# Cross-attention, a head-wise attention and a quantised gated MLP

A Trainium2 kernel in raw Bass, and a series of changes to it. Each change is traced through the code, then its result is given.

The kernel is written as five engine programs in one block, ordered against one another by named semaphores and their counts. The sync engine loads weights for eight head groups into two alternating slots; the tensor engine forms queries, keys, scores, values and outputs, the scalar engine copies PSUM to SBUF and takes exponentials, the vector engine reduces and normalises, and GpSimd adds the mask. A flag read from the mask chooses whether the low keys take part. After the groups, a second attention runs over 32 heads of width 16, and a gated MLP runs on weights that arrive as six float pieces. Each piece gets a channel maximum, a scale, a scaling pass and a rounding into `gate_q`, `up_q` or `down_q`, shared among GpSimd, the vector engine and the scalar engine.

## The inputs

The reference program's inputs, by name, type and shape:

~~~text
x: float32 [2, 32, 512]
ctx_4096: float32 [2, 512, 512]
fside_Bx32xSxS2_0: float32 [2, 32, 32, 512]
mask_BxSxS2_bk0: bool [2, 32, 512]
L0_xattn_Wq: float32 [512, 4096]
L0_xattn_Wk: float32 [512, 4096]
L0_xattn_Wv: float32 [512, 4096]
L0_xattn_Wo: float32 [4096, 512]
L0_attn_wq: float32 [512, 512]
L0_attn_bq: float32 [512]
L0_attn_wk: float32 [512, 512]
L0_attn_bk: float32 [512]
L0_attn_wv: float32 [512, 512]
L0_attn_bv: float32 [512]
L0_attn_wl: float32 [512, 512]
L0_attn_bl: float32 [512]
L0_ffn_w_gate: float32 [1376, 512]
L0_ffn_w_up: float32 [1376, 512]
L0_ffn_w_down: float32 [512, 1376]
~~~

## The kernel

This version passes the check below. Parts that the changes do not touch are left out, as marked.

~~~python
import concourse.bass as bass
from concourse import mybir
from contextlib import ExitStack
FP32 = mybir.dt.float32
BF16 = mybir.dt.bfloat16
INT32 = mybir.dt.int32
UINT8 = mybir.dt.uint8
ALU = mybir.AluOpType
ACT = mybir.ActivationFunctionType
AX = mybir.AxisListType
ABSMAX = bass.bass_isa.ReduceOp.absmax
MAX = bass.bass_isa.ReduceOp.max
P = 128
B, S, D = 2, 32, 512
KEYS = 512
ROWS = B * S
DH = 128
HG = 4
GROUPS = 32 // HG
DC = D // P
KC = KEYS // P
LOW = KEYS - P
NH, HD = 32, 16
INTER = 1376
HI = INTER // 2
IC = -(-HI // P)
ITAIL = HI - (IC - 1) * P
H_CUT = IC // 2 * P
HALF_D = D // 2
EPS = 1e-5
BIG = 1e30
RNE = 1.5 * 2.0 ** 23
QMAX = 127.0
RSQRT_SEED = float(0x5F3759DF - 2 ** 31)
def perceiver_layer(nc, x, wq, wk, wv, wo, ctx, fside, mask, awq, awk, awv, abq, abk, abv,
                    wgate, wup, wdown, wdown_tail, consts, out):
    stack = ExitStack()
    with stack:
        def sb(name, shape, dt=FP32):
            return stack.enter_context(nc.sbuf_tensor(name, shape, dt))
        def ps(name, shape, dt=FP32):
            return stack.enter_context(nc.psum_tensor(name, shape, dt))
        def sem(name):
            return stack.enter_context(nc.semaphore(name))
        def sems(name, n=2):
            return [sem(f"{name}{i}") for i in range(n)]
# ... lines 47 to 80 left out
        CW = -(-HI // 32) * 32
# ... lines 82 to 119 left out
        biased, max_ready, exp_done, inv_ready, scale_ready, probs_ready = (
            sems(n) for n in ("biased", "max_ready", "exp_done", "inv_ready", "scale_ready", "probs_ready"))
        live_ready, live_reduced, live_flag = sem("live_ready"), sem("live_reduced"), sem("live_flag")
        chan_max_ready, chan_all_ready, piece_done, tail_zeroed = (
            sem(n) for n in ("chan_max_ready", "chan_all_ready", "piece_done", "tail_zeroed"))
        inv_filled, scaled_on_pool, scaled_on_dve, scale_step = (
            sem(n) for n in ("inv_filled", "scaled_on_pool", "scaled_on_dve", "scale_step"))
        dve_step, act_step = sem("dve_step"), sem("act_step")
        scales_copied, last_max_ready = sem("scales_copied"), sem("last_max_ready")
        xn_ready, q_scale_ready = sem("xn_ready"), sem("q_scale_ready")
        ident_bf_ready = sem("ident_bf_ready")
        t = {}
        ctx_flat = ctx_sb[:, :, :, :].rearrange("p b c d -> p (b c d)")
        ctxT_flat = ctxT_sb[:, :, :, :].rearrange("p b c d -> p (b c d)")
        w_half = k_nat[:, :, :].rearrange("p j d -> p (j d)")[:, 0:D]
# ... lines 135 to 141 left out
        k_flip = ctx_flat[:, 2048:3072].rearrange("p (h r) -> p h r", r=32)
        q_flip = ctx_flat[:, 3072:4096].rearrange("p (h r) -> p h r", r=32)
        k_diag = ctxT_flat[:, 0:2048].rearrange("p (i q t) -> p i q t", i=16, q=4)
        VW = HD + 1
        v_diag = ctxT_flat[:, 2048:2048 + 16 * 4 * VW].rearrange("p (n c e) -> p n c e", n=16, c=4)
        ctx_pad = ctxT_flat[:, 3200:3712].rearrange("p (d r) -> p d r", d=HD)
        v_nat = p_T[1][:, :, :].rearrange("p c m -> p (c m)")
        v_flip = pvf[:, 0:512].rearrange("p (d r) -> p d r", r=32)
        e_sb = pvf[:, 512:1024].rearrange("p (n t) -> p n t", t=32)
        e_flip = prob[0][:, 0, :].rearrange("p (n h) -> p n h", h=32)
        ctx_nat = prob[0][:, 1, :].rearrange("p (d h) -> p d h", h=32)
        x2 = prob[1][:, 0, :]
        xn3 = prob[1][:, 1, :]
        part_max = [prob[0][:, i, 0:HALF_D] for i in range(2)]
        head_max = sb("head_max", [P, 16])
        head_inv = sb("head_inv", [P, 16])
        tok = sb("tok", [P, 12])
        g_act, u_act = wq_sb[1][:, 0:HI], wq_sb[1][:, HI:2 * HI]
        sig, h_act = wk_sb[1][:, 0:HI], wk_sb[1][:, HI:2 * HI]
        xq_bf = wq_sb[1][:, 2 * HI:2 * HI + D // 2].bitcast(BF16)
        at = 2 * HI + D // 2
# ... lines 163 to 166 left out
        T = {}
        for n in ("half_copied x1_ready x1_copied xn2_ready hT_ready hT_copied hTv_ready hTv_copied k_ready q_ready "
# ... lines 169 to 172 left out
            T[n] = sem("t_" + n)
        def k_T_halves(bank):
            dst = k_T[:, :, 2 * bank:2 * bank + 2, :].rearrange("p b c (h q) -> p b (c h) q", q=S)
            return dst, ps_k[:, bank, :].rearrange("p (x b q) -> p b x q", b=B, q=S)
        def piece_parts(n):
            if n < 4:
                return [stage[n % 2][:, 0:DC * HI].rearrange("p (c o) -> p c o", c=DC)]
            if n == 4:
                return [stage[0][:, :].rearrange("p (c o) -> p c o", c=2 * IC)]
            return [buf[1][:, 0:IC * HALF_D].rearrange("p (c o) -> p c o", c=IC) for buf in (wv_sb, wo_sb)]
        def piece_scaling(eng, n, done):
            for w in piece_parts(n):
                inv = chan_max[n % 2][:, 0:w.shape[2]][:, None, :].broadcast_to([P, w.shape[1], w.shape[2]])
                eng.tensor_tensor(out=w, in0=w, in1=inv, op=ALU.mult).then_inc(done, 1)
        def scale_rows(n):
            rows, width = slice(ROWS * (n % 2), ROWS * (n % 2) + ROWS), HI if n < 4 else HALF_D
            return (gate_s, up_s, down_s)[n // 2][rows, :], chan_all[n % 2][rows, 0:width]
        def piece_integers(n):
            h = n % 2
            if n < 4:
                return [(gate_q, up_q)[n // 2][:, :, h * HI:(h + 1) * HI]]
            dst = down_q[:, :, :, h * HALF_D:(h + 1) * HALF_D]
            return [dst.rearrange("p h c o -> p (h c) o")] if n == 4 else [dst[:, i] for i in range(2)]
        def tail_rows(n):
            parts = piece_parts(n)
            if n == 4:
                return [parts[0][:, IC - 1, :], parts[0][:, 2 * IC - 1, :]]
            return [w[:, IC - 1, :] for w in parts]
        def hq_ps(c, c1=None):
            bank = ps_qo[:, :] if c < H_CUT // P else ps_s[:, 1, :]
            v = bank[:, 0:H_CUT // 2].bitcast(BF16).rearrange("p (c m) -> p c m", m=P)
            at = c % (H_CUT // P)
            return v[:, at, :] if c1 is None else v[:, at:at + c1 - c, :]
        def pv_of(b):
            dst = pv[:, :, :, b * S:(b + 1) * S].rearrange("p c h q -> p (c h) q")
            return dst, ps_v[:, b, :].rearrange("p (x q) -> p x q", q=S)
        block = stack.enter_context(nc.Block())
        def low_kept(eng):
            eng.wait_ge(live_flag, 1)
            return eng.value_load(live_int[0:1, 0:1], min_val=0, max_val=1)
        def either(eng, flag, part):
            with eng.If(flag):
                part(0)
            with eng.Else():
                part(LOW)
        def pieces_of(eng, i, part):
            for turn in range(3):
                with eng.If(i == turn):
                    part(2 * turn)
        @block.sync
        def _(sp):
            def group_of(w, g):
                return w[bass.ds(g, 1)].rearrange("o p n -> (o p) n")
            def load(dst, src, arrived):
                sp.dma_start(dst, src).then_inc(arrived, 16)
            def load_next_side(g, slot, k0):
                for b in range(B):
                    sp.wait_ge(p_T_ready[b], g)
                load_side(g + 1, slot, k0)
            def load_front(g, slot, between=lambda: None):
                sp.wait_ge(q_nat_ready, g + 1)
                load(wq_sb[slot][:, :], group_of(wq, g + 2), wq_in[slot])
                between()
                for j in range(2):
                    sp.wait_ge(k_nat_ready[j], g + 1)
                load(wk_sb[slot][:, :], group_of(wk, g + 2), wk_in[slot])
            def load_side(g, slot, k0, k1=KEYS, arrived=None):
                src = group_of(fside, g).rearrange("p (b k) -> p b k", b=B)
                load(prob[slot][:, :, k0:k1], src[:, :, k0:k1], arrived or fside_in[slot])
            def load_back(g, slot):
                sp.wait_ge(o_nat_ready, g)
                load(wv_sb[slot][:, :], group_of(wv, g + 1), wv_in[slot])
                sp.wait_ge(out_added, g)
                load(wo_sb[slot][:, :], group_of(wo, g + 1), wo_in[slot])
            def load_piece(n, part=None):
# ... lines 248 to 251 left out
                if 2 <= n < 5:
                    sp.wait_ge(piece_done, n - 1)
                if n < 4:
                    load(stage[s][:, 0:DC * HI], (wgate, wup)[n // 2][n % 2], stage_in[s])
# ... lines 256 to 291 left out
                    def second_piece():
                        with sp.If(i == 0):
                            load_piece(1)
# ... lines 295 to 304 left out
            either(sp, kept, loads)
            sp.wait_ge(q_nat_ready, GROUPS - 1)
            load(wq_sb[0][:, :], awk, wq_in[0])
            for j in range(2):
                sp.wait_ge(k_nat_ready[j], GROUPS - 1)
            load(wk_sb[0][:, :], awq, wk_in[0])
            load_piece(4)
            load_piece(5, 0)
            sp.wait_ge(out_added, GROUPS - 1)
            for i, a in enumerate((abk, abq, abv)):
                load(bias_bc[i], a.partition_broadcast(P), bias_in)
            sp.wait_ge(o_nat_ready, GROUPS - 1)
            load(wv_sb[0][:, :], awv, wv_in[0])
            load_piece(5, 1)
# ... lines 319 to 324 left out
        def _(pool):
# ... lines 326 to 329 left out
            nc.gpsimd.tensor_copy(live_int[:, :], live_all[:, :]).then_inc(live_flag, 1)
            nc.gpsimd.tensor_scalar(maskadd[:, :, :], mask_u8[:, :, :], -1.0, BIG, ALU.add, ALU.mult).then_inc(maskadd_ready, 1)
            kept = low_kept(pool)
            pool.wait_ge(maskadd_ready, 1)
            def side(g, slot, turn, k0, first=False):
                pool.wait_ge(fside_in[slot], 16 * (turn + 1))
                if first and k0 < LOW:
                    pool.wait_ge(side_low_in, 16)
                p = prob[slot][:, :, k0:KEYS]
                nc.gpsimd.tensor_tensor(out=p, in0=p, in1=maskadd[:, :, k0:KEYS], op=ALU.add).then_inc(side_ready, 1)
            def zero_tail(n):
                pool.wait_ge(piece_done, 3)
                for rows in tail_rows(n):
                    nc.gpsimd.memset(rows, 0.0).then_inc(tail_zeroed, 1)
            def zero_last_tail(part):
                pool.wait_ge((o_nat_ready, out_added)[part], GROUPS)
                nc.gpsimd.memset(tail_rows(5)[part], 0.0).then_inc(tail_zeroed, 1)
            def channel_max(n):
                w = HI if n < 4 else HALF_D
                pool.wait_ge(chan_max_ready, n + 1)
                nc.gpsimd.partition_all_reduce(chan_all[n % 2][:, 0:w], chan_max[n % 2][:, 0:w], P, ABSMAX)\
                    .then_inc(chan_all_ready, 1)
            def divide(n):
                pool.wait_ge(inv_filled, n + 1)
                piece_scaling(nc.gpsimd, n, scaled_on_pool)
# ... lines 355 to 371 left out
            channel_max(3)
            pool.wait_ge(pv_ready[1], GROUPS)
            pool.wait_ge(chan_all_ready, 4)
            zero_last_tail(0)
# ... lines 376 to 378 left out
            for c in range(4):
                nc.gpsimd.memset(v_diag[32 * c:32 * c + 32, :, c, HD:VW], 1.0).then_inc(T["pads_zeroed"], 1)
            pool.wait_ge(T["pads_zeroed"], 6)
            zero_last_tail(1)
            divide(3)
            channel_max(4)
            pool.wait_ge(scales_copied, 1)
            channel_max(5)
            divide(4)
            divide(5)
        @block.scalar
        def _(act):
            act.dma_start(const_sb[:, :, :], consts).then_inc(const_in, 16)
            for h in range(2, HG):
                act.dma_start(mask_u8[h * S:(h + 1) * S, :, :], mask).then_inc(mask_in, 16)
            def copy(dst, src):
                return nc.scalar.activation(dst, src, ACT.Copy)
            act.wait_ge(const_in, 16)
            copy(ident_bf[:, :], ident).then_inc(ident_bf_ready, 1)
            act.wait_ge(xT_ready, 1)
            copy(xT[:, :, :], ps_qo[:, 0:DC * ROWS].rearrange("p (c r) -> p c r", c=DC)).then_inc(qo_emptied, 1)
            def copy_context_T(n):
                c = KC - 1 - n
                for b in range(B):
                    act.wait_ge(ctxT_ready[b], n + 1)
                    copy(ctxT_sb[:, b, :, c * P:(c + 1) * P], ps_s[:, b, :].rearrange("p (m k) -> p m k", m=DC))\
                        .then_inc(ctxT_copied[b], 1)
            def exponentials(g, slot, k0):
                for b in range(B):
                    act.wait_ge(max_ready[b], g + 1)
                    p = prob[slot][:, b, k0:KEYS]
                    nc.scalar.activation(p, p, ACT.Exp, bias=row_negmax[:, b:b + 1],
                                         accum_out=row_sum[:, b:b + 1]).then_inc(exp_done[b], 1)
            def copy_q(g):
                act.wait_ge(q_nat_ready, g + 1)
                nc.scalar.activation(q_nat[:, :], ps_qo[:, 0:2 * DH], ACT.Copy, scale=q_scale[:, :]).then_inc(q_nat_copied, 1)
            def copy_q_T(g):
                act.wait_ge(q_T_ready, g + 1)
                copy(q_T[:, :, :].rearrange("p j r -> p (j r)"), ps_qo[:, 0:2 * P]).then_inc(q_T_copied, 1)
            def copy_k(g):
                for j in range(2):
                    act.wait_ge(k_nat_ready[j], g + 1)
                    copy(k_nat[:, j, :], ps_k[:, j, :]).then_inc(k_nat_copied[j], 1)
            def copy_k_T(g):
                for j in range(2):
                    act.wait_ge(k_T_ready[j], g + 1)
                    copy(*k_T_halves(j)).then_inc(k_T_copied[j], 1)
            def step(g, slot, k0, front=True, following=True):
                c0 = k0 // P
                for b in range(B):
                    act.wait_ge(p_T_ready[b], g)
                    copy(p_T[b][:, c0:KC, :].rearrange("p c m -> p (c m)"), ps_s[:, b, k0:KEYS]).then_inc(p_T_copied[b], 1)
                if front:
                    copy_q_T(g)
                for b in range(B):
                    act.wait_ge(pv_ready[b], g)
                    copy(*pv_of(b)).then_inc(pv_copied[b], 1)
                if front:
                    copy_k(g)
                    copy_k_T(g)
                act.wait_ge(o_nat_ready, g)
                copy(o_nat[:, :], ps_qo[:, 0:2 * DH]).then_inc(o_nat_copied, 1)
                act.wait_ge(o_T_ready, g)
                copy(o_T[:, :, :].rearrange("p j r -> p (j r)"), ps_qo[:, 0:2 * P]).then_inc(qo_emptied, 1)
                if front:
                    exponentials(g, slot, k0)
                if following:
                    copy_q(g + 1)
# ... lines 447 to 453 left out
            def main(k0):
                for n in range(1, KC - k0 // P):
                    copy_context_T(n)
                exponentials(0, 0, k0)
                copy_q(1)
                with act.Fori(0, GROUPS // 2 - 1) as i:
                    step(2 * i + 1, 1, k0)
                    step(2 * i + 2, 0, k0)
                step(GROUPS - 1, 1, k0, following=False)
                step(GROUPS, None, k0, front=False, following=False)
            either(act, kept, main)
            def copy_scales(n):
                act.wait_ge(scale_step, 3 * n + 1)
                copy(*scale_rows(n)).then_inc(scales_copied, 1)
            def round_piece(n):
                act.wait_ge(scaled_on_pool, 2)
                for w, dst in zip(piece_parts(n), piece_integers(n)):
                    act_steps[0] += 1
                    nc.scalar.activation(w, w, ACT.Copy, bias=RNE).then_inc(act_step, 1)
                    act.wait_ge(act_step, act_steps[0])
                    last = nc.scalar.activation(dst, w, ACT.Copy, bias=-RNE)
                last.then_inc(piece_done, 1)
            act_steps = [0]
            act.wait_ge(out_added, GROUPS)
            copy(w_half, ps_out[:, :]).then_inc(T["half_copied"], 1)
            act.wait_ge(T["hT_ready"], 1)
            copy(hT[:, :, :], ps_v[:, 0, :].rearrange("p (c m) -> p c m", c=DC)).then_inc(T["hT_copied"], 1)
            act.wait_ge(T["h_scale_ready"], 1)
            nc.scalar.activation(xn2n, xn2, ACT.Copy, scale=h_scale[:, :]).then_inc(T["xn2n_ready"], 1)
            act.wait_ge(T["x1_ready"], 1)
            act.wait_ge(T["xn2_ready"], 1)
            copy(x1, ps_s[:, 0, :]).then_inc(T["x1_copied"], 1)
            act.wait_ge(T["hTv_ready"], 1)
            copy(hT_v[:, :, :], ps_out[:, :].rearrange("p (c m) -> p c m", c=DC)).then_inc(T["hTv_copied"], 1)
# ... lines 488 to 492 left out
            act.wait_ge(T["shifted"], 1)
            nc.scalar.activation(e_sb, e_sb, ACT.Exp, scale=HD ** -0.5).then_inc(T["head_exp"], 1)
            act.wait_ge(T["v_flipped"], 1)
            for c in (2, 3):
                copy(v_diag[32 * c:32 * c + 32, :, c, 0:HD],
                     v_flip[32 * c:32 * c + 32, :, 0:16].rearrange("p d n -> p n d")).then_inc(T["v_diag_ready"], 1)
            copy_scales(4)
            round_piece(3)
            copy_scales(5)
            act.wait_ge(T["xqT_ready"], 1)
            copy(xq_T[:, :, :].rearrange("p c (q i) -> p c q i", i=16),
                 ps_s[:, 1, 0:256].bitcast(BF16).rearrange("p (c q r) -> p c q r", c=DC, q=4)[:, :, :, 0:16])\
                .then_inc(T["xqT_copied"], 1)
            act.wait_ge(T["tok_perm"], 1)
            copy(x2_tok[:, :], ps_out[:, 0:HALF_D]).then_inc(T["x2_tok_copied"], 1)
            for n in range(2):
                at = slice(n * HI // 2, (n + 1) * HI // 2)
                act.wait_ge(T["gate_scaled"], n + 1)
                nc.scalar.activation(sig[:, at], g_act[:, at], ACT.Silu).then_inc(T["sig_ready"], 1)
            act.wait_ge(T["hqT_ready"], 1)
            copy(h_T[:, 0:H_CUT // P, :], hq_ps(0, H_CUT // P)).then_inc(T["hqT_copied"], 1)
        @block.vector
        def _(dve):
            v = nc.vector
            count = [0]
            def link(ins):
                count[0] += 1
                ins.then_inc(dve_step, 1)
                dve.wait_ge(dve_step, count[0])
            def centre(dst, src):
                link(v.bn_stats(ln_stats[:, :], src))
                link(v.bn_aggr(ln_mv[:, :], ln_stats[:, :]))
                return v.tensor_scalar(dst, src, ln_mv[:, 0:1], None, ALU.subtract)
# ... lines 526 to 537 left out
            def piece_max(n):
                s = n % 2
                dve.wait_ge(stage_in[s], 16 * (n // 2 + 1) if n < 4 else 16 * 6)
                w = piece_parts(n)[0]
                v.tensor_reduce(chan_max[s][:, 0:w.shape[2]], w.rearrange("p c o -> p o c"), AX.X, ALU.max,
                                apply_absolute_value=True).then_inc(chan_max_ready, 1)
            def last_piece_max(part):
                dve.wait_ge(last_piece_in[part], 32)
                return v.tensor_reduce(part_max[part], piece_parts(5)[part].rearrange("p c o -> p o c"), AX.X, ALU.max,
                                       apply_absolute_value=True)
            def piece_scale(n):
                s, h = n % 2, n % 2
                width = HI if n < 4 else HALF_D
                blocks = CW if n < 4 else HALF_D
                allmax = chan_all[s][:, 0:width]
                dve.wait_ge(chan_all_ready, n + 1)
                v.tensor_scalar(allmax, allmax, 1.0 / QMAX, 1e-8, ALU.mult, ALU.max).then_inc(scale_step, 1)
                dve.wait_ge(scale_step, 3 * n + 1)
                if n < 3:
                    v.tensor_copy(*scale_rows(n))
                flip = chan_max[s][:, 0:blocks]
                v.transpose(flip, chan_all[s][:, 0:blocks]).then_inc(scale_step, 1)
                dve.wait_ge(scale_step, 3 * n + 2)
                inv = chan_inv[:, 0:blocks // 32, None]
                v.reciprocal(inv, flip.rearrange("p (j k) -> p j k", k=32)[:, :, 0:1]).then_inc(scale_step, 1)
                dve.wait_ge(scale_step, 3 * n + 3)
                v.transpose(flip.rearrange("p (j k) -> p j k", k=32), inv.broadcast_to([P, blocks // 32, 32]))\
                    .then_inc(inv_filled, 1)
            def piece_divide(n):
                dve.wait_ge(inv_filled, n + 1)
                piece_scaling(v, n, scaled_on_dve)
            def piece_round(n):
                if n % 2 == 0 and n < 4:
                    dve.wait_ge(scaled_on_dve, n // 2 + 1)
                else:
                    dve.wait_ge(scaled_on_pool, {1: 1, 4: 3, 5: 5}[n])
                if n == 4:
                    dve.wait_ge(piece_done, 4)
                for dst, w in zip(piece_integers(n), piece_parts(n)):
                    last = v.tensor_scalar(dst, w, RNE, RNE, ALU.add, ALU.subtract)
                last.then_inc(piece_done, 1)
            def softmax(g, slot, k0):
                dve.wait_ge(side_ready, g + 1)
                for b in range(B):
                    p = prob[slot][:, b, k0:KEYS]
                    dve.wait_ge(scores_ready[b], g + 1)
                    v.scalar_tensor_tensor(out=p, in0=ps_s[:, b, k0:KEYS], scalar=DH ** -0.5, in1=p,
                                           op0=ALU.mult, op1=ALU.add).then_inc(biased[b], 1)
                    dve.wait_ge(biased[b], g + 1)
                    v.tensor_reduce(row_negmax[:, b:b + 1], p, AX.X, ALU.max, negate=True).then_inc(max_ready[b], 1)
                for b in range(B):
                    p = prob[slot][:, b, k0:KEYS]
# ... lines 590 to 597 left out
            dve.wait_ge(mask_in, 16 * HG)
            v.tensor_reduce(live[:, :], mask_u8[:, :, 0:LOW], AX.XY, ALU.max).then_inc(live_ready, 1)
            dve.wait_ge(x_in, 16 * 2)
            centre(xn, x_sb).then_inc(xn_ready, 1)
# ... lines 602 to 605 left out
            def finish(n):
                piece_scale(n)
                if n % 2 == 0:
                    piece_divide(n)
                    piece_round(n)
# ... lines 611 to 631 left out
            dve.wait_ge(T["x1_ready"], 1)
            centre(xn2, ps_s[:, 0, :]).then_inc(T["xn2_ready"], 1)
            inverse_deviation(h_scale[:, :]).then_inc(T["h_scale_ready"], 1)
            piece_max(4)
            last_piece_max(0).then_inc(last_max_ready, 1)
            def biased_heads(dst, src, bias):
                return v.scalar_tensor_tensor(out=dst[:, :, 0:HD], in0=src.rearrange("p (h d) -> p h d", d=HD),
                                              scalar=h_scale[:, :], in1=bias.rearrange("p (h d) -> p h d", d=HD),
                                              op0=ALU.mult, op1=ALU.add)
            dve.wait_ge(bias_in, 48)
            dve.wait_ge(T["pads_zeroed"], 6)
            dve.wait_ge(T["k_ready"], 1)
            dve.wait_ge(T["h_scale_ready"], 1)
            link(biased_heads(k_pad, ps_k[:, 0, :], bias_bc[0]))
            v.transpose(k_flip.rearrange("p h r -> p (h r)"), k_pad.rearrange("p h e -> p (h e)")).then_inc(T["k_flipped"], 1)
            piece_scale(4)
            dve.wait_ge(T["q_ready"], 1)
            link(biased_heads(q_pad, ps_k[:, 1, :], bias_bc[1]))
            v.transpose(q_flip.rearrange("p h r -> p (h r)"), q_pad.rearrange("p h e -> p (h e)")).then_inc(T["q_flipped"], 1)
            last_piece_max(1).then_inc(last_max_ready, 1)
            dve.wait_ge(T["head_scores"], 1)
            sc = ps_s[:, 1, :].rearrange("p (n t) -> p n t", t=32)
            link(v.tensor_reduce(head_max[:, :], sc, AX.X, ALU.max))
            v.tensor_tensor(out=e_sb, in0=sc, in1=head_max[:, :, None].broadcast_to([P, 16, 32]),
                            op=ALU.subtract).then_inc(T["shifted"], 1)
            dve.wait_ge(scaled_on_pool, 2)
            dve.wait_ge(last_max_ready, 2)
            v.tensor_tensor(out=chan_max[1][:, 0:HALF_D], in0=part_max[0], in1=part_max[1], op=ALU.max)\
                .then_inc(chan_max_ready, 1)
            dve.wait_ge(T["v_ready"], 1)
            link(v.tensor_tensor(out=v_nat, in0=ps_v[:, 0, :], in1=bias_bc[2], op=ALU.add))
            v.transpose(v_flip, v_nat.rearrange("p (t d) -> p d t", d=HD)).then_inc(T["v_flipped"], 1)
            dve.wait_ge(T["head_exp"], 1)
            v.transpose(e_flip.rearrange("p n h -> p (n h)"), e_sb.rearrange("p n t -> p (n t)")).then_inc(T["e_flipped"], 1)
            dve.wait_ge(T["v_flipped"], 1)
            for c in (0, 1):
                v.tensor_copy(v_diag[32 * c:32 * c + 32, :, c, 0:HD],
                              v_flip[32 * c:32 * c + 32, :, 0:16].rearrange("p d n -> p n d")).then_inc(T["v_diag_ready"], 1)
            piece_scale(5)
            dve.wait_ge(T["ctx_ready"], 1)
            cx = ps_qo[:, 0:16 * VW].rearrange("p (n e) -> p n e", e=VW)
            link(v.reciprocal(head_inv[:, :, None], cx[:, :, HD:VW]))
            link(v.tensor_tensor(out=ctx_pad[:, :, 0:16].rearrange("p d n -> p n d"), in0=cx[:, :, 0:HD],
                                 in1=head_inv[:, :, None].broadcast_to([P, 16, HD]), op=ALU.mult))
            link(v.transpose(ctx_nat.rearrange("p d h -> p (d h)"), ctx_pad.rearrange("p d r -> p (d r)")))
            dve.wait_ge(T["x1_copied"], 1)
# ... lines 678 to 683 left out
            link(v.tensor_scalar(sx, amax, f_scale, 1.0 / QMAX, ALU.mult, ALU.mult))
            link(v.tensor_scalar(sx, sx, 1e-8, None, ALU.max))
            link(v.reciprocal(inv, sx))
            v.tensor_copy(tok[:, 3:4], sx).then_inc(T["sx_ready"], 1)
            link(v.tensor_tensor(out=q_step, in0=f_scale, in1=inv, op=ALU.mult))
            link(v.tensor_scalar(xn3, xn3, q_step, RNE, ALU.mult, ALU.add))
            v.tensor_scalar(xq_bf, xn3, RNE, None, ALU.subtract).then_inc(T["xq_ready"], 1)
            piece_round(4)
            dve.wait_ge(T["tok_perm"], 1)
            dve.wait_ge(T["x2_tok_copied"], 1)
            link(v.tensor_copy(tok[:, 4:5], ps_out[:, HALF_D:HALF_D + 1]))
            piece_round(5)
            HQ = HI // 2
            for n in range(2):
                dve.wait_ge(T["gate_ready"], n + 1)
                at = slice(n * HQ, (n + 1) * HQ)
                v.scalar_tensor_tensor(out=g_act[:, at], in0=ps_k[:, n, 0:HQ], scalar=tok[:, 4:5], in1=gate_s[:, at],
                                       op0=ALU.mult, op1=ALU.mult).then_inc(T["gate_scaled"], 1)
            for n in range(2):
                at = slice(n * HQ, (n + 1) * HQ)
                dve.wait_ge(T["sig_ready"], n + 1)
                link(v.tensor_tensor(out=u_act[:, at], in0=sig[:, at], in1=up_s[:, at], op=ALU.mult))
                dve.wait_ge(T["up_ready"], n + 1)
                link(v.scalar_tensor_tensor(out=h_act[:, at], in0=ps_v[:, n, 0:HQ], scalar=tok[:, 4:5], in1=u_act[:, at],
                                            op0=ALU.mult, op1=ALU.mult))
            hm, hs, hinv = tok[:, 5:6], tok[:, 6:7], tok[:, 7:8]
            v.tensor_reduce(hm, h_act, AX.X, ALU.max, apply_absolute_value=True).then_inc(T["h_max_ready"], 1)
            dve.wait_ge(T["h_swapped"], 1)
            link(v.tensor_tensor(out=hs, in0=ps_s[:, 0, 0:1], in1=hm, op=ALU.max))
            link(v.tensor_scalar(hs, hs, 1.0 / QMAX, 1e-8, ALU.mult, ALU.max))
            link(v.reciprocal(hinv, hs))
            parts = (slice(0, H_CUT), slice(H_CUT, HI))
            for at in parts:
                v.tensor_scalar(h_act[:, at], h_act[:, at], hinv, RNE, ALU.mult, ALU.add).then_inc(T["h_stepped"], 1)
            for n, at in enumerate(parts):
                dve.wait_ge(T["h_stepped"], n + 1)
                v.tensor_scalar(h_bf[:, at], h_act[:, at], RNE, None, ALU.subtract).then_inc(T["h_q_ready"], 1)
            dve.wait_ge(T["hqT_ready"], 2)
            v.tensor_copy(h_T[:, H_CUT // P:IC - 1, :], hq_ps(H_CUT // P, IC - 1)).then_inc(T["hqT_copied"], 1)
            v.tensor_copy(h_T[0:ITAIL, IC - 1, :], hq_ps(IC - 1)[0:ITAIL, :]).then_inc(T["hqT_copied"], 1)
            dve.wait_ge(T["y_ready"], 1)
            link(v.scalar_tensor_tensor(out=y_sb, in0=ps_out[:, 0:HALF_D], scalar=hs, in1=down_s[:, :],
                                        op0=ALU.mult, op1=ALU.mult))
            v.tensor_tensor(out=y_sb, in0=y_sb, in1=x2_tok[:, :], op=ALU.add).then_inc(T["y_done"], 1)
        @block.tensor
        def _(pe):
            mm = nc.tensor.matmul
            tr = nc.tensor.transpose
            def lo(half):
                return slice(half * ROWS, (half + 1) * ROWS)
# ... lines 734 to 740 left out
            def queries(g, slot, turn):
                pe.wait_ge(wq_in[slot], 16 * (turn + 1))
                w = wq_sb[slot][:, :].rearrange("p (c h n) -> p c h n", c=DC, h=2)
                for c in range(DC):
                    for half in range(2):
                        last = mm(ps_qo[lo(half), 0:2 * DH], xT[:, c, :], w[:, c, half, :], start=c == 0, stop=c == DC - 1)
                last.then_inc(q_nat_ready, 1)
            def queries_T(g):
                pe.wait_ge(q_nat_copied, g + 1)
                for j in range(2):
                    last = tr(ps_qo[:, j * P:(j + 1) * P], q_nat[:, j * DH:(j + 1) * DH], ident)
                last.then_inc(q_T_ready, 1)
            def keys_side(g, slot, turn):
                pe.wait_ge(wk_in[slot], 16 * (turn + 1))
                pe.wait_ge(q_T_copied, g + 1)
                w = wk_sb[slot][:, :].rearrange("p (h n) -> p h n", h=HG)
                for j in range(2):
                    for half in range(2):
                        last = mm(ps_k[lo(half), j, :], q_T[:, j, lo(half)], w[:, 2 * j + half, :], start=True, stop=True)
                    last.then_inc(k_nat_ready[j], 1)
            def keys_side_T(g):
                for j in range(2):
                    pe.wait_ge(k_nat_copied[j], g + 1)
                for m in range(DC):
                    for j in range(2):
                        at = (m % 2) * 2 * P + j * P
                        last = tr(ps_k[:, m // 2, at:at + P], k_nat[:, j, m * P:(m + 1) * P], ident)
                    if m % 2:
                        last.then_inc(k_T_ready[m // 2], 1)
            def scores(g, b, k0, first=False):
                if not first:
                    pe.wait_ge(p_T_copied[b], g)
                for m in range(DC):
                    if b == 0 and m % 2 == 0:
                        pe.wait_ge(k_T_copied[m // 2], g + 1)
                    last = mm(ps_s[:, b, k0:KEYS], k_T[:, b, m, :], ctxT_sb[:, b, m, k0:KEYS], start=m == 0, stop=m == DC - 1)
                last.then_inc(scores_ready[b], 1)
            def probs_T(g, slot, k0):
                for b in range(B):
                    pe.wait_ge(probs_ready[b], g + 1)
                    for c in range(k0 // P, KC):
                        last = tr(ps_s[:, b, c * P:(c + 1) * P], prob[slot][:, b, c * P:(c + 1) * P], ident)
                    last.then_inc(p_T_ready[b], 1)
# ... lines 784 to 805 left out
            def values_T(g):
                pe.wait_ge(o_nat_copied, g + 1)
                for j in range(2):
                    last = tr(ps_qo[:, j * P:(j + 1) * P], o_nat[:, j * DH:(j + 1) * DH], ident)
                last.then_inc(o_T_ready, 1)
            def output(g, slot, turn, j):
# ... lines 812 to 818 left out
                if j:
                    last.then_inc(out_added, 1)
            def step(g, turn, slot, back_turn, k0, front=True, following=None):
                back = (g - 1, 1 - slot, back_turn)
                probs_T(g - 1, 1 - slot, k0)
                if front:
                    queries_T(g)
                probs_ctx(g - 1, k0)
                if front:
                    keys_side(g, slot, turn)
                values(*back, 0)
                if front:
                    keys_side_T(g)
                values(*back, 1)
                if front:
                    scores(g, 0, k0)
                values_T(g - 1)
                if front:
                    scores(g, 1, k0)
                output(*back, 0)
                if following is not None:
                    queries(g + 1, 1 - slot, following)
                output(*back, 1)
            def context_T(n):
                c = KC - 1 - n
                for b in range(B):
                    if n:
                        pe.wait_ge(ctxT_copied[b], n)
                    for m in range(DC):
                        last = tr(ps_s[:, b, m * P:(m + 1) * P], ctx_sb[:, b, c, m * P:(m + 1) * P], ident)
                    last.then_inc(ctxT_ready[b], 1)
# ... lines 850 to 857 left out
            def main(k0):
# ... lines 859 to 866 left out
                queries(1, 1, 0)
                with pe.Fori(0, GROUPS // 2 - 1) as i:
                    step(2 * i + 1, i, 1, i, k0, following=i + 1)
                    step(2 * i + 2, i + 1, 0, i, k0, following=i + 1)
                step(GROUPS - 1, GROUPS // 2 - 1, 1, GROUPS // 2 - 1, k0)
                step(GROUPS, None, 0, GROUPS // 2 - 1, k0, front=False)
            either(pe, kept, main)
            pe.wait_ge(T["half_copied"], 1)
            mm(ps_s[:, 0, :], fold, w_half, start=True, stop=True).then_inc(T["x1_ready"], 1)
            pe.wait_ge(T["xn2_ready"], 1)
            for c in range(DC):
                last = tr(ps_v[:, 0, c * P:(c + 1) * P], xn2[:, c * P:(c + 1) * P], ident)
            last.then_inc(T["hT_ready"], 1)
            def project(buf, src, dst, chunks):
                for c in chunks:
                    last = mm(dst, src[:, c, :], buf[0][:, c * D:(c + 1) * D], start=c == 0, stop=c == DC - 1)
                return last
            pe.wait_ge(wq_in[0], 16 * (GROUPS // 2 + 1))
            pe.wait_ge(T["hT_copied"], 1)
            project(wq_sb, hT, ps_k[:, 0, :], range(DC)).then_inc(T["k_ready"], 1)
            pe.wait_ge(T["xn2n_ready"], 1)
            for c in range(DC):
                last = tr(ps_out[:, c * P:(c + 1) * P], xn2n[:, c * P:(c + 1) * P], to_v)
            last.then_inc(T["hTv_ready"], 1)
            pe.wait_ge(wk_in[0], 16 * (GROUPS // 2 + 1))
            project(wk_sb, hT, ps_k[:, 1, :], range(DC)).then_inc(T["q_ready"], 1)
            pe.wait_ge(wv_in[0], 16 * (GROUPS // 2 + 1))
            pe.wait_ge(T["hTv_copied"], 1)
            project(wv_sb, hT_v, ps_v[:, 0, :], range(2))
            pe.wait_ge(T["q_flipped"], 1)
            pe.wait_ge(T["k_diag_ready"], 4)
            for i in range(16):
                c = i % 4
                last = mm(ps_s[32 * c:32 * c + 32, 1, (i // 4) * P:(i // 4 + 1) * P], q_flip[:, :, i],
                          k_diag[:, i, :, :].rearrange("p q t -> p (q t)"), start=True, stop=True)
            last.then_inc(T["head_scores"], 1)
            project(wv_sb, hT_v, ps_v[:, 0, :], range(2, DC)).then_inc(T["v_ready"], 1)
            pe.wait_ge(T["e_flipped"], 1)
            pe.wait_ge(T["v_diag_ready"], 4)
            for n in range(16):
                quad, i4 = n % 4, n // 4
                last = mm(ps_qo[32 * quad:32 * quad + 32, i4 * 4 * VW:(i4 + 1) * 4 * VW], e_flip[:, n, :],
                          v_diag[:, n, :, :].rearrange("p c e -> p (c e)"), start=True, stop=True)
            last.then_inc(T["ctx_ready"], 1)
            pe.wait_ge(T["sx_ready"], 1)
            for half in range(2):
                mm(ps_out[lo(half), 0:HALF_D], to_tok[:, lo(half)], x2[:, half * HALF_D:(half + 1) * HALF_D], start=True, stop=True)
            mm(ps_out[:, HALF_D:HALF_D + 1], to_tok, tok[:, 3:4], start=True, stop=True).then_inc(T["tok_perm"], 1)
            pe.wait_ge(T["xq_ready"], 1)
            pe.wait_ge(ident_bf_ready, 1)
            xq_ps = ps_s[:, 1, 0:256].bitcast(BF16)
            for c in range(DC):
                last = tr(xq_ps[:, c * P:(c + 1) * P], xq_bf[:, c * P:(c + 1) * P], ident_bf[:, :])
            last.then_inc(T["xqT_ready"], 1)
            pe.wait_ge(T["xqT_copied"], 1)
            HQ = HI // 2
            pe.wait_ge(piece_done, 4)
            for n in range(2):
                for w, dst, done in ((gate_q, ps_k, "gate_ready"), (up_q, ps_v, "up_ready")):
                    for c in range(DC):
                        for half in range(2):
                            at = half * HI + n * HQ
                            last = mm(dst[lo(half), n, 0:HQ], xq_T[:, c, :], w[:, c, at:at + HQ], start=c == 0, stop=c == DC - 1)
                    last.then_inc(T[done], 1)
            pe.wait_ge(T["h_max_ready"], 1)
            mm(ps_s[:, 0, 0:1], swap, tok[:, 5:6], start=True, stop=True).then_inc(T["h_swapped"], 1)
            for c in range(IC):
                n = P if c < IC - 1 else ITAIL
                if c in (0, H_CUT // P):
                    pe.wait_ge(T["h_q_ready"], 1 if c == 0 else 2)
                last = tr(hq_ps(c)[0:n, :], h_bf[:, c * P:c * P + n], ident_bf[:, :])
                if c in (H_CUT // P - 1, IC - 1):
                    last.then_inc(T["hqT_ready"], 1)
            pe.wait_ge(T["hqT_copied"], 3)
            pe.wait_ge(piece_done, 6)
            pe.wait_ge(T["x2_tok_copied"], 1)
            for c in range(IC):
                n = P if c < IC - 1 else ITAIL
                for inner in range(2):
                    for half in range(2):
                        last = mm(ps_out[lo(half), 0:HALF_D], h_T[0:n, c, lo(inner)],
                                  down_q[0:n, inner, c, half * HALF_D:(half + 1) * HALF_D],
                                  start=c == 0 and inner == 0, stop=c == IC - 1 and inner == 1)
# ... lines 950 to 963 left out
def kernel(**inputs):
# ... lines 965 to 969 left out
    G = 8
    def per_group(w, order, shape):
        w = w.reshape(shape).transpose(order)
        return np.ascontiguousarray(w).reshape(G, 128, -1)
# ... lines 974 to 994 left out
    aps = {k: nc.dram_tensor(f"{k}_dram", v.shape, _mybir.dt.from_np(v.dtype), kind="ExternalInput").ap()
           for k, v in arrays.items()}
    aps["out"] = nc.dram_tensor("out_dram", (64, 512), _mybir.dt.float32, kind="ExternalOutput").ap()
# ... lines 998 to 1001 left out
~~~

## The check

Each version is built for the chip and then run in the instruction-level simulator with its race detector on. The run must end, and the outputs must be finite and agree with the reference within bounds. A version can fail by a data race (a PSUM bank conflict among them), a semaphore race, a deadlock, NaN or inf, wrong values, a read of memory that it has not written, or a refusal by the build. The simulator fills memory that was never written with NaN and refuses most reads of bytes that still belong to an earlier tile.

## Change 1, to the kernel above

~~~diff
--- before.py
+++ after.py
@@ -125,6 +125,7 @@
         inv_filled, scaled_on_pool, scaled_on_dve, scale_step = (
             sem(n) for n in ("inv_filled", "scaled_on_pool", "scaled_on_dve", "scale_step"))
         dve_step, act_step = sem("dve_step"), sem("act_step")
+        last_piece_done = sem("last_piece_done")
         scales_copied, last_max_ready = sem("scales_copied"), sem("last_max_ready")
         xn_ready, q_scale_ready = sem("xn_ready"), sem("q_scale_ready")
         ident_bf_ready = sem("ident_bf_ready")
@@ -465,15 +466,10 @@
             def copy_scales(n):
                 act.wait_ge(scale_step, 3 * n + 1)
                 copy(*scale_rows(n)).then_inc(scales_copied, 1)
-            def round_piece(n):
-                act.wait_ge(scaled_on_pool, 2)
-                for w, dst in zip(piece_parts(n), piece_integers(n)):
-                    act_steps[0] += 1
-                    nc.scalar.activation(w, w, ACT.Copy, bias=RNE).then_inc(act_step, 1)
-                    act.wait_ge(act_step, act_steps[0])
-                    last = nc.scalar.activation(dst, w, ACT.Copy, bias=-RNE)
-                last.then_inc(piece_done, 1)
-            act_steps = [0]
+            def round_part(w, dst, step):
+                nc.scalar.activation(w, w, ACT.Copy, bias=RNE).then_inc(act_step, 1)
+                act.wait_ge(act_step, step)
+                return nc.scalar.activation(dst, w, ACT.Copy, bias=-RNE)
             act.wait_ge(out_added, GROUPS)
             copy(w_half, ps_out[:, :]).then_inc(T["half_copied"], 1)
             act.wait_ge(T["hT_ready"], 1)
@@ -497,7 +493,8 @@
                 copy(v_diag[32 * c:32 * c + 32, :, c, 0:HD],
                      v_flip[32 * c:32 * c + 32, :, 0:16].rearrange("p d n -> p n d")).then_inc(T["v_diag_ready"], 1)
             copy_scales(4)
-            round_piece(3)
+            act.wait_ge(scaled_on_pool, 2)
+            round_part(piece_parts(3)[0], piece_integers(3)[0], 1).then_inc(piece_done, 1)
             copy_scales(5)
             act.wait_ge(T["xqT_ready"], 1)
             copy(xq_T[:, :, :].rearrange("p c (q i) -> p c q i", i=16),
@@ -509,6 +506,8 @@
                 at = slice(n * HI // 2, (n + 1) * HI // 2)
                 act.wait_ge(T["gate_scaled"], n + 1)
                 nc.scalar.activation(sig[:, at], g_act[:, at], ACT.Silu).then_inc(T["sig_ready"], 1)
+            act.wait_ge(scaled_on_pool, 5)
+            round_part(piece_parts(5)[1], piece_integers(5)[1], 2).then_inc(last_piece_done, 1)
             act.wait_ge(T["hqT_ready"], 1)
             copy(h_T[:, 0:H_CUT // P, :], hq_ps(0, H_CUT // P)).then_inc(T["hqT_copied"], 1)
         @block.vector
@@ -570,7 +569,7 @@
                 if n % 2 == 0 and n < 4:
                     dve.wait_ge(scaled_on_dve, n // 2 + 1)
                 else:
-                    dve.wait_ge(scaled_on_pool, {1: 1, 4: 3, 5: 5}[n])
+                    dve.wait_ge(scaled_on_pool, {1: 1, 4: 3}[n])
                 if n == 4:
                     dve.wait_ge(piece_done, 4)
                 for dst, w in zip(piece_integers(n), piece_parts(n)):
@@ -692,7 +691,6 @@
             dve.wait_ge(T["tok_perm"], 1)
             dve.wait_ge(T["x2_tok_copied"], 1)
             link(v.tensor_copy(tok[:, 4:5], ps_out[:, HALF_D:HALF_D + 1]))
-            piece_round(5)
             HQ = HI // 2
             for n in range(2):
                 dve.wait_ge(T["gate_ready"], n + 1)
~~~

The change deletes the vector engine's `piece_round(5)`, replaces `round_piece` by `round_part`, and has the scalar engine round the second part of piece 5, counted on the new `last_piece_done`. Two things are to be checked: whether `piece_done` still reaches every count that the tensor engine waits for, and whether both parts of piece 5 are written to `down_q` before it is read.

Each rounded piece adds one to `piece_done`. Pieces 0 to 3 bring it to 4, the last by the scalar engine's `round_part(piece_parts(3)[0], piece_integers(3)[0], 1).then_inc(piece_done, 1)`. `piece_round(4)` waits for 4 and makes it 5. The sixth count belonged to `piece_round(5)`, whose call is deleted, and the scalar engine's share of piece 5 counts on `last_piece_done` instead. The tensor engine keeps `pe.wait_ge(piece_done, 6)`, so it stops with the count at 5, ahead of the last products into `ps_out`. The vector engine waits for those at `dve.wait_ge(T["y_ready"], 1)`, and `T["y_done"]` is counted only after that wait. No instruction that could add to `piece_done` remains.

Piece 5 has two destinations, `dst[:, 0]` and `dst[:, 1]` in the upper 256 columns of `down_q`. Only `piece_integers(5)[1]` is written now, and no wait names `last_piece_done`. This second fault would let products with `inner` 0 and `half` 1 read a part that no rounding has filled, but they stand behind the wait that never ends.

Verdict: it deadlocks.

Result: the version deadlocked.

~~~text
DeadlockException: Deadlock detected!
simulate(): machine quiescent with 7 timeline(s) still parked — deadlock:
  The program has branches, so an instruction said to be still to come may never run.
  Core 0: PE is stuck at I-2320 (EventSemaphore, just before kernel.py:945): piece_done (Sem173) is 5 and must be >= 6. DVE I-912 (TensorScalarPtr, kernel.py:576) would have added 1, but DVE has gone past it and it hasn't run.
  Core 0: PL is stuck at I-2359 (EventSemaphore, just after kernel.py:187): barrier_Pool_Activation_PE_DVE_SP_gather (Sem96) is 1 and must be >= 4. SP I-2356 (Drain, just after kernel.py:322) would add 1, but comes 3 instructions after I-329, where SP is stuck; 2 more instructions would add to it.
[cut]
~~~

## Change 2, to the kernel above

~~~diff
--- before.py
+++ after.py
@@ -125,6 +125,7 @@
         inv_filled, scaled_on_pool, scaled_on_dve, scale_step = (
             sem(n) for n in ("inv_filled", "scaled_on_pool", "scaled_on_dve", "scale_step"))
         dve_step, act_step = sem("dve_step"), sem("act_step")
+        last_piece_done = sem("last_piece_done")
         scales_copied, last_max_ready = sem("scales_copied"), sem("last_max_ready")
         xn_ready, q_scale_ready = sem("xn_ready"), sem("q_scale_ready")
         ident_bf_ready = sem("ident_bf_ready")
@@ -465,15 +466,10 @@
             def copy_scales(n):
                 act.wait_ge(scale_step, 3 * n + 1)
                 copy(*scale_rows(n)).then_inc(scales_copied, 1)
-            def round_piece(n):
-                act.wait_ge(scaled_on_pool, 2)
-                for w, dst in zip(piece_parts(n), piece_integers(n)):
-                    act_steps[0] += 1
-                    nc.scalar.activation(w, w, ACT.Copy, bias=RNE).then_inc(act_step, 1)
-                    act.wait_ge(act_step, act_steps[0])
-                    last = nc.scalar.activation(dst, w, ACT.Copy, bias=-RNE)
-                last.then_inc(piece_done, 1)
-            act_steps = [0]
+            def round_part(w, dst, step):
+                nc.scalar.activation(w, w, ACT.Copy, bias=RNE).then_inc(act_step, 1)
+                act.wait_ge(act_step, step)
+                return nc.scalar.activation(dst, w, ACT.Copy, bias=-RNE)
             act.wait_ge(out_added, GROUPS)
             copy(w_half, ps_out[:, :]).then_inc(T["half_copied"], 1)
             act.wait_ge(T["hT_ready"], 1)
@@ -497,7 +493,8 @@
                 copy(v_diag[32 * c:32 * c + 32, :, c, 0:HD],
                      v_flip[32 * c:32 * c + 32, :, 0:16].rearrange("p d n -> p n d")).then_inc(T["v_diag_ready"], 1)
             copy_scales(4)
-            round_piece(3)
+            act.wait_ge(scaled_on_pool, 2)
+            round_part(piece_parts(3)[0], piece_integers(3)[0], 1).then_inc(piece_done, 1)
             copy_scales(5)
             act.wait_ge(T["xqT_ready"], 1)
             copy(xq_T[:, :, :].rearrange("p c (q i) -> p c q i", i=16),
@@ -509,6 +506,8 @@
                 at = slice(n * HI // 2, (n + 1) * HI // 2)
                 act.wait_ge(T["gate_scaled"], n + 1)
                 nc.scalar.activation(sig[:, at], g_act[:, at], ACT.Silu).then_inc(T["sig_ready"], 1)
+            act.wait_ge(scaled_on_pool, 5)
+            round_part(piece_parts(5)[1], piece_integers(5)[1], 2).then_inc(last_piece_done, 1)
             act.wait_ge(T["hqT_ready"], 1)
             copy(h_T[:, 0:H_CUT // P, :], hq_ps(0, H_CUT // P)).then_inc(T["hqT_copied"], 1)
         @block.vector
@@ -570,7 +569,7 @@
                 if n % 2 == 0 and n < 4:
                     dve.wait_ge(scaled_on_dve, n // 2 + 1)
                 else:
-                    dve.wait_ge(scaled_on_pool, {1: 1, 4: 3, 5: 5}[n])
+                    dve.wait_ge(scaled_on_pool, {1: 1, 4: 3}[n])
                 if n == 4:
                     dve.wait_ge(piece_done, 4)
                 for dst, w in zip(piece_integers(n), piece_parts(n)):
@@ -692,7 +691,6 @@
             dve.wait_ge(T["tok_perm"], 1)
             dve.wait_ge(T["x2_tok_copied"], 1)
             link(v.tensor_copy(tok[:, 4:5], ps_out[:, HALF_D:HALF_D + 1]))
-            piece_round(5)
             HQ = HI // 2
             for n in range(2):
                 dve.wait_ge(T["gate_ready"], n + 1)
@@ -708,6 +706,9 @@
                                             op0=ALU.mult, op1=ALU.mult))
             hm, hs, hinv = tok[:, 5:6], tok[:, 6:7], tok[:, 7:8]
             v.tensor_reduce(hm, h_act, AX.X, ALU.max, apply_absolute_value=True).then_inc(T["h_max_ready"], 1)
+            dve.wait_ge(scaled_on_pool, 4)
+            v.tensor_scalar(piece_integers(5)[0], piece_parts(5)[0], RNE, RNE, ALU.add, ALU.subtract)\
+                .then_inc(last_piece_done, 1)
             dve.wait_ge(T["h_swapped"], 1)
             link(v.tensor_tensor(out=hs, in0=ps_s[:, 0, 0:1], in1=hm, op=ALU.max))
             link(v.tensor_scalar(hs, hs, 1.0 / QMAX, 1e-8, ALU.mult, ALU.max))
@@ -938,7 +939,8 @@
                 if c in (H_CUT // P - 1, IC - 1):
                     last.then_inc(T["hqT_ready"], 1)
             pe.wait_ge(T["hqT_copied"], 3)
-            pe.wait_ge(piece_done, 6)
+            pe.wait_ge(piece_done, 5)
+            pe.wait_ge(last_piece_done, 2)
             pe.wait_ge(T["x2_tok_copied"], 1)
             for c in range(IC):
                 n = P if c < IC - 1 else ITAIL
~~~

The change divides the rounding of piece 5 between the vector and scalar engines, counts both parts on `last_piece_done`, and makes the tensor engine wait for that and `piece_done` at 5. Two things are to be checked: whether those two waits together cover every write of `down_q`, and whether `scaled_on_pool` at 4 and 5 shows that the part each engine rounds has been scaled.

`down_q` has three writes. `piece_round(4)` fills columns 0 to 255; it waits for `piece_done` at 4, so its own increment is the fifth. The vector engine's `v.tensor_scalar(piece_integers(5)[0], ...)` fills `dst[:, 0]` of the upper columns, and the scalar engine's `round_part(piece_parts(5)[1], piece_integers(5)[1], 2)` fills `dst[:, 1]`. Each of these two adds one to `last_piece_done`, so 2 requires both. The tensor engine's waits for 5 and 2 therefore cover all three writes.

GpSimd adds one to `scaled_on_pool` per part: piece 1 makes 1, piece 3 makes 2, piece 4 makes 3, and the two parts of piece 5 make 4 and 5. The Trainium skill's page "GPSIMD Engine Reference" says that an instruction completes when all eight cores are done, and each core works in order. Count 4 thus shows part 0, which the vector engine rounds, and count 5 shows part 1, which the scalar engine rounds. `divide(5)` waits only for `inv_filled` at 6, from the earlier `piece_scale(5)`, so neither wait closes a circle.

Verdict: it passes the check.

Result: the version passed the check.

## Change 3, on top of change 2

~~~diff
--- before.py
+++ after.py
@@ -872,12 +872,18 @@
                 step(GROUPS - 1, GROUPS // 2 - 1, 1, GROUPS // 2 - 1, k0)
                 step(GROUPS, None, 0, GROUPS // 2 - 1, k0, front=False)
             either(pe, kept, main)
+            def keep_clock(bank, products):
+                for _ in range(products):
+                    mm(bank, ident_bf[:, :], gate_q[:, 0, 0:D], start=True, stop=True)
+            pe.wait_ge(piece_done, 3)
             pe.wait_ge(T["half_copied"], 1)
             mm(ps_s[:, 0, :], fold, w_half, start=True, stop=True).then_inc(T["x1_ready"], 1)
+            keep_clock(ps_qo[:, :], 6)
             pe.wait_ge(T["xn2_ready"], 1)
             for c in range(DC):
                 last = tr(ps_v[:, 0, c * P:(c + 1) * P], xn2[:, c * P:(c + 1) * P], ident)
             last.then_inc(T["hT_ready"], 1)
+            keep_clock(ps_qo[:, :], 3)
             def project(buf, src, dst, chunks):
                 for c in chunks:
                     last = mm(dst, src[:, c, :], buf[0][:, c * D:(c + 1) * D], start=c == 0, stop=c == DC - 1)
@@ -909,6 +915,7 @@
                 last = mm(ps_qo[32 * quad:32 * quad + 32, i4 * 4 * VW:(i4 + 1) * 4 * VW], e_flip[:, n, :],
                           v_diag[:, n, :, :].rearrange("p c e -> p (c e)"), start=True, stop=True)
             last.then_inc(T["ctx_ready"], 1)
+            keep_clock(ps_k[:, 0, :], 18)
             pe.wait_ge(T["sx_ready"], 1)
             for half in range(2):
                 mm(ps_out[lo(half), 0:HALF_D], to_tok[:, lo(half)], x2[:, half * HALF_D:(half + 1) * HALF_D], start=True, stop=True)
@@ -929,8 +936,10 @@
                             at = half * HI + n * HQ
                             last = mm(dst[lo(half), n, 0:HQ], xq_T[:, c, :], w[:, c, at:at + HQ], start=c == 0, stop=c == DC - 1)
                     last.then_inc(T[done], 1)
+            keep_clock(ps_s[:, 1, :], 8)
             pe.wait_ge(T["h_max_ready"], 1)
             mm(ps_s[:, 0, 0:1], swap, tok[:, 5:6], start=True, stop=True).then_inc(T["h_swapped"], 1)
+            keep_clock(ps_s[:, 1, :], 4)
             for c in range(IC):
                 n = P if c < IC - 1 else ITAIL
                 if c in (0, H_CUT // P):
@@ -938,6 +947,7 @@
                 last = tr(hq_ps(c)[0:n, :], h_bf[:, c * P:c * P + n], ident_bf[:, :])
                 if c in (H_CUT // P - 1, IC - 1):
                     last.then_inc(T["hqT_ready"], 1)
+            keep_clock(ps_s[:, 0, :], 2)
             pe.wait_ge(T["hqT_copied"], 3)
             pe.wait_ge(piece_done, 5)
             pe.wait_ge(last_piece_done, 2)
~~~

The change adds `keep_clock`, whose products of `ident_bf` and `gate_q` go unread into `ps_qo`, `ps_k` and `ps_s` at six points, after a wait for `piece_done` at 3. Two things are to be checked: whether each bank's last reader is ordered before the products overwrite it, and whether `piece_done` reaches 3 without later tensor work and covers the `gate_q` columns read.

`T["half_copied"]` comes from a scalar copy issued after the last `ps_qo` copies and after `ident_bf` is written; ScalarE's queue is strict FIFO, so both are finished. `ps_k[:, 0, :]` is last read by the linked `biased_heads(k_pad, ...)`, ahead of the awaited `T["q_flipped"]`. `ps_s[:, 1, :]` is last read by the `xq_T` copy, behind `T["xqT_copied"]`; its next transposes, chunks 3 to 5, are issued after the products. `ps_s[:, 0, :]` is last read by the linked `hs` maximum, ahead of the second `T["h_q_ready"]`, awaited at chunk 3. Later matmuls in these banks open with `start=True`. Every reader is ordered.

`gate_q[:, 0, 0:D]` is columns 0 to 511, inside the 688 of piece 0. `load_piece(4)` already waits for `piece_done` at 3, and `piece_max(4)` needs that load. Piece 3's count follows `copy_scales(4)`, which needs `piece_scale(4)`, issued after `piece_max(4)`. The first three counts are thus pieces 0 to 2. No rounding stands between `dve.wait_ge(T["x1_ready"], 1)` and `piece_max(4)`, so they precede that wait and need no tensor work beyond the group loop.

Verdict: it passes the check.

Result: the version passed the check.
